# A change to a kernel

A Trainium2 kernel in Tile for eight cores. Each change is traced through the code before it is run; then its result is given, and at the end why.

## The inputs

From the reference program:

~~~python
kernel_name = 'mk_cond_resid_d2_seqx_r4_3ade89'
~~~

The reference program's inputs, by name, type and shape, before any split over the cores:

~~~text
x: bfloat16 [128, 64, 1024]
cond_128: bfloat16 [128, 128]
fside_S_0: bfloat16 [64]
L0_cond_weight: bfloat16 [64, 16, 9]
L0_cond_c_weight: bfloat16 [64, 128]
L1_cond_W0: bfloat16 [128, 128]
L1_cond_b0: bfloat16 [128]
L1_cond_W1: bfloat16 [128, 128]
L1_cond_b1: bfloat16 [128]
L1_cond_W2: bfloat16 [128, 8]
L1_cond_b2: bfloat16 [8]
L1_cond_weight: bfloat16 [8, 64, 64, 1]
L1_cond_bias_k: bfloat16 [8, 64]
~~~

## The kernel

This version passes the check below.

~~~python
import numpy as np
from concourse import mybir, bass
from concourse.libnrt import PhysicalAddress, get_dma_mask_from_physical, logical_to_physical_core_id
BF = mybir.dt.bfloat16
F32 = mybir.dt.float32
ALU = mybir.AluOpType
ACTF = mybir.ActivationFunctionType
NP = 8
GROUPS = [(0, 1), (1, 2), (2, 4), (4, 6), (6, 8)]
def input_shard_spec():
    m = ("core_a", "core_b", "hbm")
    return {"x": (m, None, None), "cond_128": (m, None)}
def _phys(lg, arm):
    return logical_to_physical_core_id(lg, arm.node_id_4, trn_type="TRN2")
def _nbits(m):
    return bin(m).count("1")
def _store_order():
    items = []
    for i in range(NP):
        t = 8.0 + 2.9 * i
        items.append((t, 0, i))
        for r in range(1, 4):
            items.append((t + 2.5, r, i))
        for r in range(4, 8):
            items.append((max(t + 3.0, 8.0 + 2.0 + 5.0 * (i + 1)), r, i))
    return [(r, i) for _, r, i in sorted(items)]
def kernel(tc, ins, outs):
    nc = tc.nc
    out = outs[0]
    x = ins["x"]
    with (
        tc.sbuf_pool(name="const", bufs=1) as cp,
        tc.sbuf_pool(name="work", bufs=3) as wp,
        tc.psum_pool(name="pprep", bufs=2) as pprep,
        tc.psum_pool(name="pconv", bufs=4) as pconv,
        tc.psum_pool(name="pout", bufs=2) as pout,
    ):
        recv = [cp.tile([128, 7, 1024], BF, name=f"recv{i}") for i in range(NP)]
        res = [cp.tile([128, 1024], BF, name=f"res{i}") for i in range(NP)]
        xg = [cp.tile([128, 2 * (b - a), 1032], BF, name=f"xg{a}") for a, b in GROUPS]
        xt = [xg[g][:, 2 * (i - a) : 2 * (i - a) + 2] for i in range(NP) for g, (a, b) in enumerate(GROUPS) if a <= i < b]
        with tc.manual_schedule():
            _compute(tc, nc, ins, x, cp, wp, pprep, pconv, pout, res, xg, xt)
        pid = nc.sync.partition_id()
        with tc.collective(replica_groups=[list(range(8))], shared_outs=[r[:] for r in recv], sems=2 * NP) as cc:
            for arm in tc.SwitchCoreId([mybir.EngineType.Pool]):
                lgc = arm.logical
                r = lgc % 8
                dst = _phys(lgc - r, arm)
                pa = PhysicalAddress.from_phys(dst)
                if r != 0:
                    mask = get_dma_mask_from_physical(arm.pa.phys, dst)
                    for i in range(NP):
                        cc.remote_dma(
                            recv[i][:, r - 1], res[i][:], remote_sem=cc.sems[2 * i + (r >= 4)], pid=pa.pnc,
                            routing_id=pa.rid, dma_engine_mask=mask,
                        )
                else:
                    cc.wait_entry_barrier(synchronizes=[q[:] for q in recv])
                    for i in range(NP):
                        for cls, rr in ((0, range(1, 4)), (1, range(4, 8))):
                            n = sum(_nbits(get_dma_mask_from_physical(_phys(lgc + q, arm), arm.pa.phys)) for q in rr)
                            cc.wait_inc(cc.sems[2 * i + cls], n, acquire=[recv[i][:, rr[0] - 1 : rr[-1]]])
        with tc.If(pid == 0):
            for r, i in _store_order():
                b = (r * NP + i) * 2
                src = res[i][:] if r == 0 else recv[i][:, r - 1]
                dst = out[b : b + 2].rearrange("b c l -> (b c) l")
                cuts = (0, 512, 1024) if r == 0 and i == 0 else (0, 1024)
                for u, v in zip(cuts, cuts[1:]):
                    nc.sync.dma_start(out=dst[:, u:v], in_=src[:, u:v])
def _compute(tc, nc, ins, x, cp, wp, pprep, pconv, pout, res, xg, xt):
    c_sb = cp.tile([16, 128], BF, name="c_sb")
    nc.sync.dma_start(out=c_sb[:], in_=ins["cond_128"][:, :])
    w0 = cp.tile([128, 128], BF, name="w0")
    nc.sync.dma_start(out=w0[:], in_=ins["L1_cond_W0"][:, :])
    bc = cp.tile([128, 3], BF, name="bc")
    rows = cp.tile([1, 8], BF, name="rows")
    b2r = rows[:]
    nc.sync.dma_start(out=bc[:, 0:1], in_=ins["L1_cond_b0"][:].unsqueeze(1))
    w1 = cp.tile([128, 128], BF, name="w1")
    nc.sync.dma_start(out=w1[:], in_=ins["L1_cond_W1"][:, :])
    nc.sync.dma_start(out=bc[:, 1:2], in_=ins["L1_cond_b1"][:].unsqueeze(1))
    w2 = cp.tile([128, 8], BF, name="w2")
    nc.sync.dma_start(out=w2[:], in_=ins["L1_cond_W2"][:, :])
    def load_x(g, eng=nc.sync):
        a, b = GROUPS[g]
        eng.dma_start(out=xg[g][0:64, :, 4:1028], in_=x[2 * a : 2 * b].rearrange("b c l -> c b l"))
    load_x(0)
    warm = cp.tile([128, 128], BF, name="warm")
    nc.vector.memset(warm[:], 0.0)
    dmy = cp.tile([1, 8], F32, name="dmy")
    nc.vector.memset(dmy[:], 0.0)
    dmy2 = cp.tile([1, 8], F32, name="dmy2")
    nc.scalar.activation(dmy2[:], dmy[:], ACTF.Gelu)
    ones = cp.tile([1, 16], BF, name="ones")
    nc.vector.memset(ones[:], 1.0)
    half = cp.tile([16, 8], F32, name="half")
    nc.vector.memset(half[:], 0.5)
    ident = cp.tile([128, 128], BF, name="ident")
    nc.gpsimd.memset(ident[:], 0.0)
    nc.gpsimd.affine_select(
        out=ident[:], in_=ident[:], pattern=[[-1, 128]], compare_op=ALU.not_equal, fill=1.0, base=0, channel_multiplier=1
    )
    nc.gpsimd.dma_start(out=b2r, in_=ins["L1_cond_b2"][:].unsqueeze(0))
    wc = cp.tile([64, 144], BF, name="wc")
    nc.gpsimd.dma_start(out=wc[:], in_=ins["L0_cond_weight"][:, :, :].rearrange("o c k -> o (c k)"))
    cw = cp.tile([64, 128], BF, name="cw")
    nc.sync.dma_start(out=cw[:], in_=ins["L0_cond_c_weight"][:, :])
    wk = cp.tile([128, 4, 64], BF, name="wk")
    nc.sync.dma_start(
        out=wk[:].rearrange("p a i -> p (a i)"),
        in_=ins["L1_cond_weight"][:, :, :, :].rearrange("k (oh ol) i u -> (k oh) (ol i u)", ol=4),
    )
    load_x(1)
    bkl = cp.tile([128, 4], BF, name="bkl")
    for s in range(2):
        nc.gpsimd.dma_start(out=bc[64 * s : 64 * s + 64, 2:3], in_=ins["fside_S_0"][:].unsqueeze(1))
    nc.gpsimd.dma_start(out=bkl[:], in_=ins["L1_cond_bias_k"][:, :].rearrange("k (oh ol) -> (k oh) ol", ol=4))
    load_x(2)
    load_x(3)
    for g in range(len(GROUPS)):
        nc.vector.memset(xg[g][:, :, 0:4], 0.0)
        nc.vector.memset(xg[g][:, :, 1028:1032], 0.0)
    at = cp.tile([128, NP, 128], BF, name="at")
    nc.vector.memset(at[:], 0.0)
    gm = cp.tile([64, 4], BF, name="gm")
    m16 = cp.tile([128, 16], BF, name="m16")
    idh = cp.tile([128, 64], F32, name="idh")
    with nc.allow_low_precision("sums of zeros and a single one"):
        nc.vector.tensor_reduce(
            gm[:], ident[0:64, 0:64].rearrange("p (r c) -> p r c", r=4), axis=mybir.AxisListType.X, op=ALU.add
        )
        nc.vector.tensor_reduce(m16[:], ident[:].rearrange("p (k o) -> p o k", o=16), axis=mybir.AxisListType.X, op=ALU.add)
    nc.vector.tensor_tensor(idh[:], ident[:, 0:64], ident[:, 64:128], op=ALU.add)
    wcm = cp.tile([64, 10, 4, 16], BF, name="wcm")
    nc.vector.memset(wcm[:, 9], 0.0)
    def shift(i, eng, u=0, v=1031, ss=slice(0, 2)):
        eng.tensor_copy(xt[i][64:128, ss, u:v], xt[i][0:64, ss, u + 1 : v + 1])
    def ps(shape):
        return pprep.tile(shape, F32, tag="prep", name="prep")
    mm = nc.tensor.matmul
    wps = pconv.tile([128, 512], F32, name="cps")
    def warmup(n):
        for _ in range(n):
            mm(wps[:, 0:128], lhsT=warm[:], rhs=warm[:], start=True, stop=True)
    cT_p = ps([128, 16])
    cT = cp.tile([128, 16], BF, name="cT")
    h_p = ps([128, 16])
    h1 = cp.tile([128, 16], BF, name="h1")
    h2_p = ps([128, 16])
    h2 = cp.tile([128, 16], BF, name="h2")
    lg = ps([16, 8])
    def make_wcm(eng, r):
        n = r.stop - r.start
        eng.tensor_tensor(
            wcm[:, 0:9, r].rearrange("p k r c -> p r c k"),
            wc[:].rearrange("p (c k) -> p c k", k=9).unsqueeze(1).to_broadcast([64, n, 16, 9]),
            gm[:, r].unsqueeze(2).unsqueeze(3).to_broadcast([64, n, 16, 9]),
            op=ALU.mult,
        )
    warmup(15)
    mm(cT_p[:], lhsT=c_sb[:], rhs=ident[0:16, 0:16], start=True, stop=True)
    nc.vector.tensor_copy(cT[:], cT_p[:])
    warmup(4)
    mm(h_p[:], lhsT=w0[:], rhs=cT[:], start=True, stop=True)
    nc.scalar.activation(h1[:], h_p[:], ACTF.Gelu, bias=bc[:, 0:1])
    warmup(6)
    mm(h2_p[:], lhsT=w1[:], rhs=h1[:], start=True, stop=True)
    nc.scalar.activation(h2[:], h2_p[:], ACTF.Gelu, bias=bc[:, 1:2])
    warmup(5)
    mm(lg[:], lhsT=h2[:], rhs=w2[:], start=True, stop=False)
    mm(lg[:], lhsT=ones[:], rhs=b2r, start=False, stop=True)
    warmup(9)
    nm = cp.tile([16, 1], F32, name="nm")
    d = cp.tile([16, 8], F32, name="d")
    nc.vector.tensor_tensor_reduce(d[:], lg[:], half[:], 1.0, -3.0e38, op0=ALU.mult, op1=ALU.max, accum_out=nm[:])
    t = cp.tile([16, 8], F32, name="t")
    nc.scalar.activation(t[:], lg[:], ACTF.Tanh, bias=nm[:], scale=-0.5)
    make_wcm(nc.gpsimd, slice(3, 4))
    make_wcm(nc.vector, slice(0, 3))
    lw_p = ps([128, 5, 64])
    for a in range(5):
        mm(
            lw_p[:, a], lhsT=wcm[:, 2 * a : 2 * a + 2].rearrange("p k r c -> p (k r c)"), rhs=ident[0:64, 0:64], start=True,
            stop=(a != 2),
        )
        if a == 2:
            mm(lw_p[:, a], lhsT=ident[0:64, :], rhs=ident[0:64, 0:64], start=False, stop=True)
    lw = cp.tile([128, 5, 64], BF, name="lw")
    nc.scalar.copy(lw[:], lw_p[:])
    den = cp.tile([16, 8], F32, name="den")
    nc.vector.tensor_scalar(den[:], t[:], 1.0, None, op0=ALU.add)
    rden = cp.tile([16, 8], F32, name="rden")
    nc.vector.reciprocal(rden[:], den[:])
    shift(0, nc.gpsimd, 0, 520, slice(1, 2))
    shift(0, nc.vector, 0, 520, slice(0, 1))
    num = cp.tile([16, 8], F32, name="num")
    se = cp.tile([16, 1], F32, name="se")
    nc.vector.scalar_tensor_tensor(num[:], t[:], 1.0, rden[:], op0=ALU.subtract, op1=ALU.mult, accum_out=se[:])
    rse = cp.tile([16, 1], F32, name="rse")
    nc.vector.reciprocal(rse[:], se[:])
    attr = cp.tile([16, 8, 16], BF, name="attr")
    nc.vector.tensor_scalar(attr[:], num[:].unsqueeze(2).to_broadcast([16, 8, 16]), rse[:], None, op0=ALU.mult)
    shift(0, nc.vector, 520, 1031)
    bkx = cp.tile([128, 16, 4], BF, name="bkx")
    nc.gpsimd.tensor_tensor(
        bkx[:], m16[:].unsqueeze(2).to_broadcast([128, 16, 4]), bkl[:].unsqueeze(1).to_broadcast([128, 16, 4]), op=ALU.mult
    )
    shift(1, nc.gpsimd)
    load_x(4, nc.gpsimd)
    ys = [None] * NP
    def evac(eng, o, p, b):
        if eng == "a":
            nc.scalar.activation(o, p, ACTF.Identity, bias=b)
        else:
            nc.vector.tensor_scalar(o, p, b, None, op0=ALU.add)
    cpss = {}
    def conv_mm(i, u, v, taps=range(5)):
        if (i, u) not in cpss:
            cpss[i, u] = pconv.tile([128, 512], F32, name="cps")
        cps = cpss[i, u]
        for a in taps:
            for s in range(2):
                mm(
                    cps[64 * s : 64 * s + 64, 0 : v - u], lhsT=lw[:, a], rhs=xt[i][:, s, u + 2 * a : v + 2 * a],
                    start=(a == 0), stop=(a == 4),
                )
    def conv_out(i, u, v, eng):
        if ys[i] is None:
            ys[i] = wp.tile([128, 1024], BF, name="y")
        evac(eng, ys[i][:, u:v], cpss[i, u][:, 0 : v - u], bias[:, i : i + 1])
    def stage2(i, u, v, eng):
        ops_ = pout.tile([128, 512], F32, name="ops")
        mm(ops_[:, 0 : v - u], lhsT=at[:, i], rhs=ys[i][:, u:v], start=True, stop=True)
        evac(eng, res[i][:, u:v], ops_[:, 0 : v - u], aggb[:, i : i + 1])
    cw_p = ps([128, 64])
    mm(cw_p[:], lhsT=cw[:], rhs=ident[0:64, 0:64], start=True, stop=True)
    cwT = cp.tile([128, 64], BF, name="cwT")
    nc.scalar.copy(cwT[:], cw_p[:])
    warmup(8)
    aT_p = ps([128, 16])
    mm(aT_p[:], lhsT=attr[:].rearrange("p k o -> p (k o)"), rhs=ident[0:16, 0:16], start=True, stop=True)
    R = cp.tile([128, 16, 16], BF, name="R")
    nc.vector.tensor_tensor(
        R[:], aT_p[:].unsqueeze(1).to_broadcast([128, 16, 16]), m16[:].unsqueeze(2).to_broadcast([128, 16, 16]), op=ALU.mult
    )
    conv_mm(0, 0, 256, (0, 1, 2))
    bi_p = ps([128, 8])
    cTs = cT[:].rearrange("p (a s) -> p s a", s=2)
    for s in range(2):
        mm(bi_p[64 * s : 64 * s + 64], lhsT=cwT[:], rhs=cTs[:, s], start=True, stop=True)
    bias = cp.tile([128, 8], F32, name="bias")
    nc.scalar.activation(bias[:], bi_p[:], ACTF.Identity, bias=bc[:, 2:3])
    conv_mm(0, 0, 256, (3, 4))
    conv_out(0, 0, 256, "a")
    attT = cp.tile([128, 16], BF, name="attT")
    nc.scalar.copy(attT[:], aT_p[:])
    conv_mm(0, 256, 512)
    conv_out(0, 256, 512, "a")
    Rs = R[:].rearrange("p o (a s) -> p s o a", s=2)
    ag_p = ps([128, 4, 16, 8])
    for ol in range(4):
        for s in range(2):
            mm(ag_p[64 * s : 64 * s + 64, ol], lhsT=wk[:, ol], rhs=Rs[:, s], start=True, stop=True)
    ab_p = ps([128, 8])
    aTs = attT[:].rearrange("p (a s) -> p s a", s=2)
    for s in range(2):
        mm(ab_p[64 * s : 64 * s + 64], lhsT=bkx[:].rearrange("p a b -> p (a b)"), rhs=aTs[:, s], start=True, stop=True)
    aggb = cp.tile([128, 8], F32, name="aggb")
    def make_at(i):
        for s in range(2):
            q = slice(64 * s, 64 * s + 64)
            nc.vector.tensor_tensor(
                at[q, i, q].rearrange("p (h l) -> p l h", l=4), ag_p[q, :, :, i], idh[q].rearrange("p (h l) -> p l h", l=4), op=ALU.add
            )
    make_at(0)
    nc.scalar.copy(aggb[:], ab_p[:])
    conv_mm(0, 512, 768)
    stage2(0, 0, 256, "a")
    stage2(0, 256, 512, "v")
    conv_out(0, 512, 768, "v")
    conv_mm(0, 768, 1024)
    conv_out(0, 768, 1024, "a")
    make_at(1)
    conv_mm(1, 0, 512, (0, 1))
    stage2(0, 512, 768, "a")
    stage2(0, 768, 1024, "v")
    conv_mm(1, 0, 512, (2, 3, 4))
    conv_out(1, 0, 512, "a")
    for i in range(1, NP):
        conv_mm(i, 512, 1024)
        conv_out(i, 512, 1024, "v")
        stage2(i, 0, 512, "a")
        if i + 1 < NP:
            shift(i + 1, nc.vector)
            make_at(i + 1)
            conv_mm(i + 1, 0, 512)
            conv_out(i + 1, 0, 512, "a")
        stage2(i, 512, 1024, "v")
~~~

## The check

Each version is built for the chip and then run in the instruction-level simulator with its race detector on. The run must end, and the outputs must be finite and agree with the reference within bounds. A version can fail by a data race, a semaphore race, a deadlock, NaN or inf, wrong values, a read of memory that it has not written, or a refusal by the build. The simulator fills memory that was never written with NaN and refuses most reads of bytes that still belong to an earlier tile. Tile gives a tile its slot at its first write; tiles of one tag take their slots in the order in which the code first writes them, while other ready work may be reordered; a deadlock over slots is found when the kernel is built.

## Change 1, to the kernel above

~~~diff
--- before.py
+++ after.py
@@ -14,16 +14,19 @@
     return logical_to_physical_core_id(lg, arm.node_id_4, trn_type="TRN2")
 def _nbits(m):
     return bin(m).count("1")
+PIECES = [(0, 0, 512), (0, 512, 1024)] + [(i, 0, 1024) for i in range(1, NP)]
 def _store_order():
     items = []
-    for i in range(NP):
-        t = 8.0 + 2.9 * i
-        items.append((t, 0, i))
+    link = 0.0
+    for k, (i, u, v) in enumerate(PIECES):
+        t = 9.5 if k == 0 else 10.5 + 2.9 * i
+        items.append((t, 0, k))
         for r in range(1, 4):
-            items.append((t + 2.5, r, i))
+            items.append((t + 3.2, r, k))
+        link = max(link, t + 0.6) + 4.85 * (v - u) / 1024
         for r in range(4, 8):
-            items.append((max(t + 3.0, 8.0 + 2.0 + 5.0 * (i + 1)), r, i))
-    return [(r, i) for _, r, i in sorted(items)]
+            items.append((link + 2.0, r, k))
+    return [(r, k) for _, r, k in sorted(items)]
 def kernel(tc, ins, outs):
     nc = tc.nc
     out = outs[0]
@@ -32,17 +35,17 @@
         tc.sbuf_pool(name="const", bufs=1) as cp,
         tc.sbuf_pool(name="work", bufs=3) as wp,
         tc.psum_pool(name="pprep", bufs=2) as pprep,
-        tc.psum_pool(name="pconv", bufs=4) as pconv,
-        tc.psum_pool(name="pout", bufs=2) as pout,
+        tc.psum_pool(name="pag", bufs=1) as pag,
+        tc.psum_pool(name="pconv", bufs=5) as pconv,
     ):
         recv = [cp.tile([128, 7, 1024], BF, name=f"recv{i}") for i in range(NP)]
         res = [cp.tile([128, 1024], BF, name=f"res{i}") for i in range(NP)]
         xg = [cp.tile([128, 2 * (b - a), 1032], BF, name=f"xg{a}") for a, b in GROUPS]
         xt = [xg[g][:, 2 * (i - a) : 2 * (i - a) + 2] for i in range(NP) for g, (a, b) in enumerate(GROUPS) if a <= i < b]
         with tc.manual_schedule():
-            _compute(tc, nc, ins, x, cp, wp, pprep, pconv, pout, res, xg, xt)
+            _compute(tc, nc, ins, x, cp, wp, pprep, pag, pconv, res, xg, xt)
         pid = nc.sync.partition_id()
-        with tc.collective(replica_groups=[list(range(8))], shared_outs=[r[:] for r in recv], sems=2 * NP) as cc:
+        with tc.collective(replica_groups=[list(range(8))], shared_outs=[r[:] for r in recv], sems=2 * len(PIECES)) as cc:
             for arm in tc.SwitchCoreId([mybir.EngineType.Pool]):
                 lgc = arm.logical
                 r = lgc % 8
@@ -50,26 +53,24 @@
                 pa = PhysicalAddress.from_phys(dst)
                 if r != 0:
                     mask = get_dma_mask_from_physical(arm.pa.phys, dst)
-                    for i in range(NP):
+                    for k, (i, u, v) in enumerate(PIECES):
                         cc.remote_dma(
-                            recv[i][:, r - 1], res[i][:], remote_sem=cc.sems[2 * i + (r >= 4)], pid=pa.pnc,
+                            recv[i][:, r - 1, u:v], res[i][:, u:v], remote_sem=cc.sems[2 * k + (r >= 4)], pid=pa.pnc,
                             routing_id=pa.rid, dma_engine_mask=mask,
                         )
                 else:
                     cc.wait_entry_barrier(synchronizes=[q[:] for q in recv])
-                    for i in range(NP):
+                    for k, (i, u, v) in enumerate(PIECES):
                         for cls, rr in ((0, range(1, 4)), (1, range(4, 8))):
                             n = sum(_nbits(get_dma_mask_from_physical(_phys(lgc + q, arm), arm.pa.phys)) for q in rr)
-                            cc.wait_inc(cc.sems[2 * i + cls], n, acquire=[recv[i][:, rr[0] - 1 : rr[-1]]])
+                            cc.wait_inc(cc.sems[2 * k + cls], n, acquire=[recv[i][:, rr[0] - 1 : rr[-1], u:v]])
         with tc.If(pid == 0):
-            for r, i in _store_order():
+            for r, k in _store_order():
+                i, u, v = PIECES[k]
                 b = (r * NP + i) * 2
-                src = res[i][:] if r == 0 else recv[i][:, r - 1]
-                dst = out[b : b + 2].rearrange("b c l -> (b c) l")
-                cuts = (0, 512, 1024) if r == 0 and i == 0 else (0, 1024)
-                for u, v in zip(cuts, cuts[1:]):
-                    nc.sync.dma_start(out=dst[:, u:v], in_=src[:, u:v])
-def _compute(tc, nc, ins, x, cp, wp, pprep, pconv, pout, res, xg, xt):
+                src = res[i][:, u:v] if r == 0 else recv[i][:, r - 1, u:v]
+                nc.sync.dma_start(out=out[b : b + 2].rearrange("b c l -> (b c) l")[:, u:v], in_=src)
+def _compute(tc, nc, ins, x, cp, wp, pprep, pag, pconv, res, xg, xt):
     c_sb = cp.tile([16, 128], BF, name="c_sb")
     nc.sync.dma_start(out=c_sb[:], in_=ins["cond_128"][:, :])
     w0 = cp.tile([128, 128], BF, name="w0")
@@ -133,8 +134,8 @@
         )
         nc.vector.tensor_reduce(m16[:], ident[:].rearrange("p (k o) -> p o k", o=16), axis=mybir.AxisListType.X, op=ALU.add)
     nc.vector.tensor_tensor(idh[:], ident[:, 0:64], ident[:, 64:128], op=ALU.add)
-    wcm = cp.tile([64, 10, 4, 16], BF, name="wcm")
-    nc.vector.memset(wcm[:, 9], 0.0)
+    wcm = cp.tile([128, 10, 4, 16], BF, name="wcm")
+    nc.vector.memset(wcm[0:64, 9], 0.0)
     def shift(i, eng, u=0, v=1031, ss=slice(0, 2)):
         eng.tensor_copy(xt[i][64:128, ss, u:v], xt[i][0:64, ss, u + 1 : v + 1])
     def ps(shape):
@@ -154,7 +155,7 @@
     def make_wcm(eng, r):
         n = r.stop - r.start
         eng.tensor_tensor(
-            wcm[:, 0:9, r].rearrange("p k r c -> p r c k"),
+            wcm[0:64, 0:9, r].rearrange("p k r c -> p r c k"),
             wc[:].rearrange("p (c k) -> p c k", k=9).unsqueeze(1).to_broadcast([64, n, 16, 9]),
             gm[:, r].unsqueeze(2).unsqueeze(3).to_broadcast([64, n, 16, 9]),
             op=ALU.mult,
@@ -182,7 +183,7 @@
     lw_p = ps([128, 5, 64])
     for a in range(5):
         mm(
-            lw_p[:, a], lhsT=wcm[:, 2 * a : 2 * a + 2].rearrange("p k r c -> p (k r c)"), rhs=ident[0:64, 0:64], start=True,
+            lw_p[:, a], lhsT=wcm[0:64, 2 * a : 2 * a + 2].rearrange("p k r c -> p (k r c)"), rhs=ident[0:64, 0:64], start=True,
             stop=(a != 2),
         )
         if a == 2:
@@ -208,7 +209,6 @@
         bkx[:], m16[:].unsqueeze(2).to_broadcast([128, 16, 4]), bkl[:].unsqueeze(1).to_broadcast([128, 16, 4]), op=ALU.mult
     )
     shift(1, nc.gpsimd)
-    load_x(4, nc.gpsimd)
     ys = [None] * NP
     def evac(eng, o, p, b):
         if eng == "a":
@@ -223,15 +223,34 @@
         for a in taps:
             for s in range(2):
                 mm(
-                    cps[64 * s : 64 * s + 64, 0 : v - u], lhsT=lw[:, a], rhs=xt[i][:, s, u + 2 * a : v + 2 * a],
+                    cps[64 * s : 64 * s + 64, 0 : v - u], lhsT=lw[:, a] if i == 0 else lwf[i][:, a, 64 * s : 64 * s + 64], rhs=xt[i][:, s, u + 2 * a : v + 2 * a],
                     start=(a == 0), stop=(a == 4),
                 )
     def conv_out(i, u, v, eng):
-        if ys[i] is None:
-            ys[i] = wp.tile([128, 1024], BF, name="y")
-        evac(eng, ys[i][:, u:v], cpss[i, u][:, 0 : v - u], bias[:, i : i + 1])
+        if i == 0:
+            if ys[i] is None:
+                ys[i] = wp.tile([128, 1024], BF, name="y")
+            evac(eng, ys[i][:, u:v], cpss[i, u][:, 0 : v - u], bias[:, i : i + 1])
+        else:
+            evac(eng, res[i][:, u:v], cpss[i, u][:, 0 : v - u], bias2[:, i : i + 1])
+    lwf = {}
+    bias2 = cp.tile([128, 8], F32, name="bias2")
+    def fold_mm(i):
+        f1 = ps([128, 4, 128])
+        for a in range(4):
+            mm(f1[:, a], lhsT=wcm[:, 2 * a : 2 * a + 2].rearrange("p k r c -> p (k r c)"), rhs=at[:, i], start=True, stop=True)
+        f2 = ps([128, 129])
+        mm(f2[:, 0:128], lhsT=wcm[:, 8:10].rearrange("p k r c -> p (k r c)"), rhs=at[:, i], start=True, stop=True)
+        mm(f2[:, 128:129], lhsT=at[:, i], rhs=biasb[:, i : i + 1], start=True, stop=True)
+        lwf[i] = wp.tile([128, 5, 128], BF, name="lwf")
+        return f1, f2
+    def fold_out(i, f):
+        f1, f2 = f
+        nc.scalar.copy(lwf[i][:, 0:4], f1[:])
+        nc.vector.tensor_copy(lwf[i][:, 4], f2[:, 0:128])
+        nc.vector.tensor_scalar(bias2[:, i : i + 1], f2[:, 128:129], aggb[:, i : i + 1], None, op0=ALU.add)
     def stage2(i, u, v, eng):
-        ops_ = pout.tile([128, 512], F32, name="ops")
+        ops_ = pconv.tile([128, 512], F32, name="cps")
         mm(ops_[:, 0 : v - u], lhsT=at[:, i], rhs=ys[i][:, u:v], start=True, stop=True)
         evac(eng, res[i][:, u:v], ops_[:, 0 : v - u], aggb[:, i : i + 1])
     cw_p = ps([128, 64])
@@ -252,6 +271,12 @@
         mm(bi_p[64 * s : 64 * s + 64], lhsT=cwT[:], rhs=cTs[:, s], start=True, stop=True)
     bias = cp.tile([128, 8], F32, name="bias")
     nc.scalar.activation(bias[:], bi_p[:], ACTF.Identity, bias=bc[:, 2:3])
+    biasb = cp.tile([128, 8], BF, name="biasb")
+    nc.gpsimd.tensor_copy(biasb[:], bias[:])
+    nc.vector.tensor_tensor(
+        wcm[0:64, 4].rearrange("p r c -> p (r c)"), wcm[0:64, 4].rearrange("p r c -> p (r c)"), ident[0:64, 0:64], op=ALU.add
+    )
+    nc.vector.tensor_copy(wcm[64:128], wcm[0:64])
     conv_mm(0, 0, 256, (3, 4))
     conv_out(0, 0, 256, "a")
     attT = cp.tile([128, 16], BF, name="attT")
@@ -259,7 +284,7 @@
     conv_mm(0, 256, 512)
     conv_out(0, 256, 512, "a")
     Rs = R[:].rearrange("p o (a s) -> p s o a", s=2)
-    ag_p = ps([128, 4, 16, 8])
+    ag_p = pag.tile([128, 4, 16, 8], F32, name="ag_p")
     for ol in range(4):
         for s in range(2):
             mm(ag_p[64 * s : 64 * s + 64, ol], lhsT=wk[:, ol], rhs=Rs[:, s], start=True, stop=True)
@@ -276,25 +301,27 @@
             )
     make_at(0)
     nc.scalar.copy(aggb[:], ab_p[:])
+    make_at(1)
     conv_mm(0, 512, 768)
     stage2(0, 0, 256, "a")
     stage2(0, 256, 512, "v")
     conv_out(0, 512, 768, "v")
+    f = fold_mm(1)
     conv_mm(0, 768, 1024)
     conv_out(0, 768, 1024, "a")
-    make_at(1)
-    conv_mm(1, 0, 512, (0, 1))
+    fold_out(1, f)
     stage2(0, 512, 768, "a")
     stage2(0, 768, 1024, "v")
-    conv_mm(1, 0, 512, (2, 3, 4))
-    conv_out(1, 0, 512, "a")
+    load_x(4, nc.scalar)
     for i in range(1, NP):
+        if i + 1 < NP:
+            make_at(i + 1)
+        conv_mm(i, 0, 512)
+        if i + 1 < NP:
+            f = fold_mm(i + 1)
         conv_mm(i, 512, 1024)
+        if i + 1 < NP:
+            fold_out(i + 1, f)
+            shift(i + 1, nc.vector)
+        conv_out(i, 0, 512, "a")
         conv_out(i, 512, 1024, "v")
-        stage2(i, 0, 512, "a")
-        if i + 1 < NP:
-            shift(i + 1, nc.vector)
-            make_at(i + 1)
-            conv_mm(i + 1, 0, 512)
-            conv_out(i + 1, 0, 512, "a")
-        stage2(i, 512, 1024, "v")
~~~

### Trace

1. The diff, in order:
- `PIECES` and `_store_order`: nine pieces, tile 0 cut in two; `items` now hold a piece index.
- Pools: `pout` (2) goes, `pag` (1) arrives, `pconv` goes from 4 to 5.
- Collective: `sems=2 * len(PIECES)`, sliced `remote_dma`, `wait_inc` and stores.
- `wcm` grows to 128 partitions, with its old users sliced to `0:64`.
- `load_x(4, ...)` moves from gpsimd to scalar, later.
- `conv_mm` and `conv_out` take `lwf` and `bias2` for i > 0; `fold_mm` and `fold_out` are new; `stage2` uses tag `cps`.
- `biasb`, the identity added to tap 4, and the copy to `wcm[64:128]`.
- `ag_p` moves to `pag`; the tail is re-ordered.

2. PSUM space. `f1` is 4*128*4 = 2048 B, one bank. `f2` is 129*4 = 516 B, `ag_p` is 4*16*8*4 = 2048 B. Banks: pprep 2 + pag 1 + pconv 5 = 8, the PSUM page's count of the Trainium skill. No matmul output crosses a bank: `f1[:, a]` is 512 B at offset 512a.

3. SBUF. `recv` 114688 + `res` 16384 + `xg` 33024 = 164096 B per partition. New are `lwf` 3*1280 = 3840 B and two small bias tiles; `wcm` keeps 1280 B per partition. Growth is under 5 KiB and far from the limit.

4. Does the `cps` tag deadlock with stage 2 sharing it? First writes run: wps A, c(0,0) B, c(0,256) C, c(0,512) D, ops(0) E, ops(256) A, c(0,768) B, ops(512) C, ops(768) E or A. Second use of A needs `warmup(8)`, the last user of `wps`, already issued on the PE. B needs `conv_out(0, 0, 256, "a")`; C needs `conv_out(0, 256, 512, "a")`; D needs `conv_out(0, 512, 768, "v")`. Each precedes its reuse and none waits on the reuser. In the loop, every holder is evacuated in the preceding code. At i=7 two tiles are written and drained. No cycle.

5. Does `prep` with two slots stall? After `cw_p`, `aT_p`: `bi_p` reuses cw_p's slot after `cwT`; `ab_p` reuses bi_p's after `bias`; `f1` takes aT_p's after `R` and `attT`; `f2` takes ab_p's after `nc.scalar.copy(aggb[:], ab_p[:])`, written earlier. `fold_out(1)` frees both before `fold_mm(2)`. With `ag_p` still under `prep` the pair would not fit; the `pag` line removes that holder.

6. Engine-order cycle in the loop? At i=1: DVE `make_at(2)`; PE conv(1,0), fold(2), conv(1,512); ACT `lwf[2][:, 0:4]`, DVE `lwf[2][:, 4]`, `bias2`, `shift(2)`; then the two evacuations. Fold(2) needs `at[:, 2]`, made first. The folded copies need only fold(2). Conv(2,0) needs `lwf[2]` and `shift(2)`, both ahead. At i=4 `lwf[5]` reuses `lwf[2]`'s slot, whose readers were conv(2). At i=7 no fold is called and `lwf[7]` came at i=6. Everything points backwards.

7. Is the fold's algebra right? `wcm[o,k,(r c)]` is the masked weight. `f1[:, a]` = sum over p of `wcm[p, k r c] * at[p, n]`. `at` was zeroed and only diagonal blocks `at[q, i, q]` are written, so column block s sees partitions 64s..64s+63 only; hence the copy of `wcm` into the upper half. The conv uses `lwf[i][:, a, 64 * s : 64 * s + 64]`, K=128, M=64, landing on partitions 64s. That equals at-transposed times the conv, per sample.

8. Is the residual kept? The old `lw_p[:, 2]` adds `ident[0:64, :]`, identity on rows 0..63, tap 4. The new add puts identity into `wcm[0:64, 4]`, whose flattened (r c) index meets those rows. Could that add be seen by `lw_p`, doubling it? The `lw_p` matmuls precede it in code, and Tile tracks the write-after-read. Copy to `64:128` follows on DVE with a tracked dependency, so the upper half has the identity too.

9. Is every byte of `wcm` written before use? Rows 0..63: tap 9 by memset, r=3 by gpsimd, r=0..2 by vector. Rows 64..127: the whole-tile copy. `lhsT=wcm[:, 8:10]` reads tap 9, zero in both halves.

10. Bias. Original: at-transposed (conv + bias) + aggb. New: `f2[:, 128:129]` = at-transposed `biasb` column i, plus `aggb` column i. `biasb` is bf16, matching the stationary dtype; gpsimd reads SBUF `bias`, not PSUM, so the engine is legal. Rounding differs slightly: one bf16 weight rounding replaces a rounded `y`. Comparable magnitude.

11. Accumulation flags. In `f2` the second `start=True` clears the bits of the bank, not the data, and the first group was finished, so its 128 columns stand. `f1` has four one-matmul groups, equally safe.

12. Legality of new DVE work. The tap-4 add has both inputs at partition 0, the same quadrant. `fold_out`'s ops take one PSUM tensor, with `aggb` as a pointer. ACT reads `f1`, DVE reads `f2`: different banks. `conv_out` pairs also read separate banks.

13. `load_x(4, nc.scalar)`: xg[4] columns 4..1027; first readers are `shift(6)` at i=5 and conv(6). The DMA is issued before the loop; a plain copy from ACT is HWDGE, which the Trainium skill's DMA page allows. Pool loses only an issue.

14. Collective. Senders write `recv[i][:, r-1, u:v]` with sem 2k or 2k+1, k = 0..8, indices 0..17, 18 allocated. k=0: columns 0:512, sems 0/1; k=1: 512:1024, sems 2/3; k=8: tile 7, sems 16/17. The receiver waits the same mask bit sum, once per semaphore, so no increments mix. Acquire slices `0:3` and `3:7` match r-1. The mask depends on cores, not width, so splitting keeps n per piece.

15. Stores. Eight ranks times nine pieces = 72; tile 0 gets both halves, others all 1024 columns; each output byte is written once. r=0 reads `res[i][:, u:v]`, filled by stage 2 for i=0 and by `conv_out` halves for i>0. The order list affects timing alone: Pool's waits do not depend on the stores.

16. Forecast: no fault met. The riskiest new access is the 128-partition `wcm` read in `fold_mm`, closed by `nc.vector.tensor_copy(wcm[64:128], wcm[0:64])` ahead of it. Remaining doubt is tolerance and builder limits not printed; a pass is expected.

Verdict before the run: it passes the check (chance of passing: 87 in 100).

### Result

The version passed the check.

## Why change 1 passed

A near version deadlocked:

~~~text
concourse.bass_interp.DeadlockException: Deadlock detected!
Tile prep_376 (needed by I-377, InstMatmult from kernel.py::243) is waiting for a slot of tag 'prep' (without tag= or offset=, a tile's tag is its name) of pool 'pprep' (bufs=2); all of that tag's slots are held by prep_335, prep_371.
If the tiles on a line above must be live at the same time, raise bufs= for their tag or give some of them another tag.
Core 0, ins I-378, InstMatmult from kernel.py::244 deadlocked waiting for instruction I-377, InstMatmult from kernel.py::243 to start in instruction I-378
[cut]
~~~

From that version to this one:

~~~diff
--- before.py
+++ after.py
@@ -36,6 +36,6 @@
         tc.sbuf_pool(name="work", bufs=3) as wp,
         tc.psum_pool(name="pprep", bufs=2) as pprep,
-        tc.psum_pool(name="pconv", bufs=4) as pconv,
-        tc.psum_pool(name="pout", bufs=2) as pout,
+        tc.psum_pool(name="pag", bufs=1) as pag,
+        tc.psum_pool(name="pconv", bufs=5) as pconv,
     ):
         recv = [cp.tile([128, 7, 1024], BF, name=f"recv{i}") for i in range(NP)]
@@ -44,5 +44,5 @@
         xt = [xg[g][:, 2 * (i - a) : 2 * (i - a) + 2] for i in range(NP) for g, (a, b) in enumerate(GROUPS) if a <= i < b]
         with tc.manual_schedule():
-            _compute(tc, nc, ins, x, cp, wp, pprep, pconv, pout, res, xg, xt)
+            _compute(tc, nc, ins, x, cp, wp, pprep, pag, pconv, res, xg, xt)
         pid = nc.sync.partition_id()
         with tc.collective(replica_groups=[list(range(8))], shared_outs=[r[:] for r in recv], sems=2 * len(PIECES)) as cc:
@@ -71,5 +71,5 @@
                 src = res[i][:, u:v] if r == 0 else recv[i][:, r - 1, u:v]
                 nc.sync.dma_start(out=out[b : b + 2].rearrange("b c l -> (b c) l")[:, u:v], in_=src)
-def _compute(tc, nc, ins, x, cp, wp, pprep, pconv, pout, res, xg, xt):
+def _compute(tc, nc, ins, x, cp, wp, pprep, pag, pconv, res, xg, xt):
     c_sb = cp.tile([16, 128], BF, name="c_sb")
     nc.sync.dma_start(out=c_sb[:], in_=ins["cond_128"][:, :])
@@ -251,5 +251,5 @@
         nc.vector.tensor_scalar(bias2[:, i : i + 1], f2[:, 128:129], aggb[:, i : i + 1], None, op0=ALU.add)
     def stage2(i, u, v, eng):
-        ops_ = pout.tile([128, 512], F32, name="ops")
+        ops_ = pconv.tile([128, 512], F32, name="cps")
         mm(ops_[:, 0 : v - u], lhsT=at[:, i], rhs=ys[i][:, u:v], start=True, stop=True)
         evac(eng, res[i][:, u:v], ops_[:, 0 : v - u], aggb[:, i : i + 1])
@@ -285,5 +285,5 @@
     conv_out(0, 256, 512, "a")
     Rs = R[:].rearrange("p o (a s) -> p s o a", s=2)
-    ag_p = ps([128, 4, 16, 8])
+    ag_p = pag.tile([128, 4, 16, 8], F32, name="ag_p")
     for ol in range(4):
         for s in range(2):
~~~

The change could most easily have broken on slots of tag `prep`. `ag_p` is read by every `make_at(i)` up to `make_at(7)`, which runs in the loop's i=6 trip. `fold_mm` needs two more tiles at once: `f1` and `f2`.

In the near version all three shared `pprep` (bufs=2). The message says `prep_376` waits while `prep_335` and `prep_371` hold both slots. The hunk at line 251 prints the `bias2` line of `fold_out`, so lines 243 and 244 are `f2`'s two matmuls and `prep_376` is `f2`. Five numbers earlier, ahead of four matmuls, `prep_371` is `f1`; `prep_335` is `ag_p`, the only older `prep` tile with readers still to come. `f1` is freed by `nc.scalar.copy(lwf[i][:, 0:4], f1[:])`. In code order that copy stands behind `conv_out(0, 768, 1024, "a")`, whose matmuls stand behind `f2`'s on the PE. `ag_p`'s later readers `make_at(2)` onward stand behind `fold_out(1, f)` on the Vector engine. So in that order neither slot can be freed, and the message reports both as still held.

`ag_p = pag.tile([128, 4, 16, 8], F32, name="ag_p")` removes the permanent holder: `f1` takes `aT_p`'s slot and `f2` takes `ab_p`'s, both already read. The bank for it comes from giving stage 2 the `cps` tag: 2+4+2 became 2+1+5, still the 8 banks the Trainium skill's PSUM page gives.

The deciding rule comes from the message: a tile waits while all slots of its tag are held by live tiles. In the kernel before change 1, no `f1` or `f2` existed, so a long-lived `ag_p` was harmless.

On a chip. No chip run of this version is shown, and a pass in the simulator leaves that open.

The trace in hindsight. The forecast was right. Step 5 decided it: `f2` gets `ab_p`'s slot, and "With `ag_p` still under `prep` the pair would not fit", which the near run bears out. Recounted: 8 banks, 18 semaphores and 72 stores hold.

Step 15 is false at "Pool's waits do not depend on the stores" as far as `cc.wait_inc` goes: it puts no wait on Pool by default. It declares a count, and the `nc.sync` stores reading the acquired slices wait for it.

Step 16 named the `wcm` read as riskiest, while the near failure lay in `prep`. The pass settles its doubts about tolerance and builder limits, for the simulator only. No step rested on left-out lines.

To carry over. When a change adds tiles to a shared PSUM tag, list which older tile of that tag is still read later, and count it with all tiles live together before trusting `bufs`.
